# A change to a kernel

A Trainium2 kernel in raw Bass. Each change is traced through the code before it is run; then its result is given, and at the end why.

## The kernel

This version passes the check below. Parts that the changes do not touch are left out, as marked.

~~~python
import concourse.bass as bass
from concourse import mybir
from contextlib import ExitStack, contextmanager
import numpy as np
F32 = mybir.dt.float32
BF16 = mybir.dt.bfloat16
F16 = mybir.dt.float16
I32 = mybir.dt.int32
U32 = mybir.dt.uint32
ALU = mybir.AluOpType
ACT = mybir.ActivationFunctionType
AX = mybir.AxisListType
NB = 64
S = 33
# ... lines 15 to 24 left out
class Chain:
    def __init__(self, eng, sem):
        self.eng, self.sem, self.n, self.at = eng, sem, 0, None
    def __call__(self, ins):
        ins.then_inc(self.sem, 1)
        self.n += 1
        self.eng.wait_ge(self.sem, self.n if self.at is None else self.at + self.n)
# ... lines 32 to 38 left out
        self.at = None
        self.n = start + count * per
class Hold:
    def __init__(self, eng, passed):
        self.eng, self.passed = eng, passed
    def __call__(self, sem, value):
        self.eng.wait_ge(sem, value)
# ... lines 46 to 51 left out
def sbuf(nc, ctx, name, shape, dt=F32):
    return ctx.enter_context(nc.sbuf_tensor(unique(nc, name), shape, dt))
def psum(nc, ctx, name, shape, dt=F32):
# ... lines 55 to 59 left out
def stage(nc, names):
    Retired.entered += 1
    number = Retired.entered
    held = ExitStack()
    sems = [held.enter_context(nc.semaphore(unique(nc, n))) for n in names.split()]
    yield sems
    for s in sems:
        nc.gpsimd.sem_clear(s)
    for last, old in [r for r in Retired.waiting if r[0] < number]:
        old.close()
    Retired.waiting = [r for r in Retired.waiting if r[0] >= number] + [(Retired.entered, held)]
# ... lines 71 to 78 left out
LNU = [424, 424, 424, 420, 420]
# ... lines 80 to 85 left out
def layernorm(nc, cst, src, dst, gain=None, shift=None, fetch=()):
    with ExitStack() as ctx:
# ... lines 88 to 91 left out
        rstd = sbuf(nc, ctx, "rstd", [128, n, LNU[0]], F32)
        (centered, copied, squared_act, squared_dve, var_ready, logged, rstd_ready, scaled, shifted, fetched) = ctx.enter_context(
            stage(nc, "centered copied squared_act squared_dve var_ready logged rstd_ready scaled shifted fetched"))
# ... lines 95 to 112 left out
        def _(pe):
            def center(c):
                nc.tensor.matmul(cen(c), cst["cen"], part(src, c), start=True, stop=True).then_inc(centered, 1)
            def var(c):
# ... lines 117 to 123 left out
            var(0)
            center(3)
            var(1)
            center(4)
            for c in range(2, n):
                var(c)
# ... lines 130 to 132 left out
        def _(act):
            def square(c):
                act.wait_ge(centered, c + 1)
                nc.scalar.activation(squares(c), cen(c), ACT.Square).then_inc(squared_act, 1)
            def root(c):
                act.wait_ge(var_ready, c + 1)
                r = rstd[:, c, 0:LNU[c]]
                nc.scalar.activation(r, var_ps[:, c % 3, 0:LNU[c]], ACT.Ln, bias=cst["eps"]).then_inc(logged, 1)
                act.wait_ge(logged, c + 1)
                nc.scalar.activation(r, r, ACT.Exp, scale=-0.5).then_inc(rstd_ready, 1)
            nc.scalar.preload_act_table_set("natural_log_exp_and_others")
# ... lines 144 to 150 left out
        def _(dve):
# ... lines 152 to 156 left out
            def scale(c):
                dve.wait_ge(rstd_ready, c + 1)
                d, x, r = part(dst, c), cen(c), rstd[:, c, 0:LNU[c]]
                if gain is None:
# ... lines 161 to 169 left out
def layernorm_twice(nc, cst, src, once, twice, gain, shift, cols, fetch):
    with ExitStack() as ctx:
# ... lines 172 to 175 left out
        rstd = sbuf(nc, ctx, "rstd", [128, n, 2, LNU[0]], F32)
        eps2 = sbuf(nc, ctx, "eps2", [128, 1], F32)
        (cols_loaded, eps2_set, centered, copied, squared_act, squared_dve, var_ready, logged, logged_twice, rstd_ready, scaled,
         scaled_twice, shifted, fetched) = ctx.enter_context(
            stage(nc, "cols_loaded eps2_set centered copied squared_act squared_dve var_ready logged logged_twice rstd_ready scaled "
# ... lines 181 to 199 left out
        def _(pe):
            def center(c):
                nc.tensor.matmul(cen(c), cst["cen"], part(src, c), start=True, stop=True).then_inc(centered, 1)
            def var(c):
# ... lines 204 to 210 left out
            var(0)
            center(3)
            var(1)
            center(4)
            for c in range(2, n):
                var(c)
# ... lines 217 to 219 left out
        def _(act):
            def square(c):
                act.wait_ge(centered, c + 1)
                nc.scalar.activation(squares(c), cen(c), ACT.Square).then_inc(squared_act, 1)
            def root(c):
                act.wait_ge(var_ready, c + 1)
                v, r = var_ps[:, c % 3, 0:LNU[c]], rstd[:, c, :, 0:LNU[c]]
                nc.scalar.activation(r[:, 0, :], v, ACT.Ln, bias=cst["eps"]).then_inc(logged, 1)
                nc.scalar.activation(r[:, 1, :], v, ACT.Ln, scale=1.0 + EPS, bias=eps2[:, :]).then_inc(logged_twice, 1)
                act.wait_ge(logged, c + 1)
                act.wait_ge(logged_twice, c + 1)
                nc.scalar.activation(r, r, ACT.Exp, scale=-0.5).then_inc(rstd_ready, 1)
            nc.scalar.preload_act_table_set("natural_log_exp_and_others")
# ... lines 233 to 243 left out
        def _(dve):
# ... lines 245 to 249 left out
            def scale(c):
                dve.wait_ge(rstd_ready, c + 1)
                r = rstd[:, c, :, 0:LNU[c]]
# ... lines 253 to 262 left out
def tokenize(nc, cst, constants, mdct_dram, frames_dram, hT):
    with ExitStack() as ctx:
# ... lines 265 to 269 left out
        (mdct_loaded, const_loaded, framed, kept, blanked) = ctx.enter_context(stage(nc, "mdct_loaded const_loaded framed kept blanked"))
        loaded = ctx.enter_context(stage(nc, " ".join(f"loaded{c}" for c in range(NCH))))
# ... lines 272 to 314 left out
SQ = 13
SEQS = [13, 13, 13, 13, 12]
NSC = len(SEQS)
SCW = SQ * S
NI = NL * NSC
LAST = NI - NSC
# ... lines 321 to 327 stand in the diff
    l, c = j // NSC, j % NSC
    return l, c * SCW, SEQS[c] * S
def by_seq(ap):
    return ap.rearrange("p (b s) -> p b s", s=S)
def mamba_lstm(nc, cst, w_dram, cw_dram, lstm_dram, xn, m, hT, norm):
    with ExitStack() as ctx:
        def sb(name, shape, dt=F32):
            return sbuf(nc, ctx, name, shape, dt)
        w = sb("w", [128, NL, MWID])
        cw = sb("cw", [128, DCV, DIN])
        norm([(w[:, 0, :], w_dram[0]), (cw[:, :, :], cw_dram[0].unsqueeze(0).broadcast_to([128, DCV, DIN]))])
        wt = sb("wt", [128, 2, DCV, DIN])
        diag = sb("diag", [128, NL, 2, 128])
# ... lines 341 to 357 stand in the diff
        var = sb("var", [128, SCW])
        rstd = sb("rstd", [128, SCW])
        Bs = sb("Bs", [128, NBS, BG, SCW])
        Cs = sb("Cs", [128, NBS, BG, SCW])
        dBu = sb("dBu", [128, 2, 2 * SCW])
        hst = sb("hst", [128, HR, 2 * SCW])
# ... lines 364 to 373 left out
        bc_rows = nc.dram_tensor(unique(nc, "bc_rows"), [3, 2 * DST, SCW], F32, kind="Internal").ap()
        dA = psum(nc, ctx, "dA", [128, 2, 2 * BANK], F32)
        py = psum(nc, ctx, "py", [128, 2, BANK], F32)
        side = psum(nc, ctx, "side", [128, BANK], F32)
        gate_ps = psum(nc, ctx, "gate_ps", [128, BANK], F32)
        pre = gate_ps[:, 0:4 * NB].rearrange("p (g b) -> p g b", b=NB)
        act3 = gate_ps[:, 4 * NB:7 * NB].rearrange("p (g b) -> p g b", b=NB)
        (w_loaded, cw_loaded, l_loaded, l_zeroed, ones_set, edge_set, built_first, built, chain, x_ready, u_raw, z_ready, z_raw, u_gated,
# ... lines 382 to 389 stand in the diff
            stage(nc, "wop_ready wop_kept cent_ready cent_kept sq_ready var_ready var_kept var_logged rstd_ready m_scaled m_done"))
        (diag_ready, bias_set, lw_ready, gates_ready, gated, prods_ready, c_ready, tc_ready, r_ready, hs_kept, fused, fused_added) = ctx.enter_context(
            stage(nc, "diag_ready bias_set lw_ready gates_ready gated prods_ready c_ready tc_ready r_ready hs_kept fused fused_added"))
        b_loaded = ctx.enter_context(stage(nc, " ".join(f"b_loaded{k}" for k in range(NBS))))
        c_loaded = ctx.enter_context(stage(nc, " ".join(f"c_loaded{k}" for k in range(NBS))))
        block = ctx.enter_context(nc.Block())
        def W(l, name, a=0, n=None):
            at, width = MW[name]
            return w[:, l, at + a:at + (width if n is None else a + n)]
        def source(j):
            l, at, n = item(j)
# ... lines 401 to 403 left out
        def bank(j, what):
            if j == 0 and what in ("d0", "d1"):
                return py[:, int(what[1]), :]
            if j < 2 and what in ("x1", "z0"):
                return py[:, 0 if what == "x1" else 1, :]
            return gate_ps[:, :] if j < 2 and what == "z1" else side[:, :]
        @block.sync
        def _(sp):
# ... lines 412 to 418 left out
            def store(j):
                l, at, n = item(j)
                sp.wait_ge(xd_done, j + 1)
                sp.dma_start(bc_rows[j % 3, :, 0:n], xd[DTR:DTR + 2 * DST, j % 2, 0:n]).then_inc(rows_stored, 16)
            def rows(j, first, k):
                l, at, n = item(j)
# ... lines 425 to 434 left out
            for j in range(NI):
                l, at, n = item(j)
# ... lines 437 to 451 left out
        def _(pe):
            def mm(out, weight, moving, **kw):
                return nc.tensor.matmul(out, weight, moving, **kw)
            def project(j, k):
                l, at, n = item(j)
                if k == 3 or k == 5:
                    h = (k - 3) // 2
                    if h == 0:
# ... lines 460 to 463 left out
                        elif j >= 1:
# ... lines 465 to 469 left out
                        if j >= 2:
                            pe.wait_ge(d_read, 2 * j)
                    elif j == 1:
                        pe.wait_ge(d_read, 1)
                    elif j >= 2:
                        pe.wait_ge(u_raw, 2 * j - 3)
                    for r in range(DCV):
                        if j == 0 and h == 0:
                            pe.wait_ge(built_first, r + 1)
                        o = by_seq(bank(j, f"x{h}")[:, 0:n])[:, :, r:S]
# ... lines 480 to 482 left out
                if k == 7 or k == 8:
                    h = k - 7
                    if j == 1:
                        if h == 0:
                            pe.wait_ge(d_read, 2)
                        else:
                            pe.wait_ge(z_gated, 1)
                    elif j >= 2:
# ... lines 491 to 494 left out
                    mm(bank(j, f"z{h}")[:, 0:n], W(l, "wi", DIN + h * 128, 128), source(j), start=True,
# ... lines 496 to 503 left out
            def delta(j, h):
                l, at, n = item(j)
                if h == 0:
# ... lines 507 to 510 left out
                    if j >= 3:
                        pe.wait_ge(var_kept, j - 2)
                elif j == 0:
                    pe.wait_ge(z_gated, 1)
                else:
                    pe.wait_ge(d_read, 2 * j + 1)
                mm(bank(j, f"d{h}")[:, 0:n], W(l, "dw", h * 128, 128)[0:DTR + 2 * DST + 1, :], xd[:, j % 2, 0:n],
                   start=True, stop=True).then_inc(d_ready, 1)
            def back(j, k):
                l, at, n = item(j)
                if k == 12:
                    pe.wait_ge(xd_done, min(j + 4, NI))
                    pe.wait_ge(d_read, 2 * min(j + 3, NI))
                    if j >= 1:
                        pe.wait_ge(var_kept, j)
# ... lines 526 to 563 left out
            def fuse(c):
                l, at, n = item(LAST + c)
# ... lines 566 to 569 left out
                elif c >= 1:
# ... lines 571 to 575 left out
            def add(g):
                j, k = g // DST, g % DST
                l, at, n = item(j)
# ... lines 579 to 598 left out
            for g in range(NI * DST):
# ... lines 600 to 604 left out
                if (k == 6 or k == (2 if j else 3)) and j < LSTM_ITEMS:
# ... lines 606 to 610 left out
                elif j >= 1:
                    back(j - 1, k)
                elif k in (12, 15):
# ... lines 614 to 616 left out
                if k == 14 and j + 1 < LSTM_ITEMS:
# ... lines 618 to 624 left out
        def _(act):
            a = nc.scalar.activation
            link = Chain(act, chain)
            def opened(j):
                l, at, n = item(j)
                for h in range(2):
                    act.wait_ge(x_ready, 2 * j + h + 1)
                    last = a(u[:, j, h, 0:n], bank(j, f"x{h}")[:, 0:n], ACT.Silu, bias=W(l, "cb", h, 1))
                last.then_inc(u_gated, 1)
                for h in range(2):
                    act.wait_ge(z_ready, 2 * j + h + 1)
                    last = a(sz[:, j, h, 0:n], bank(j, f"z{h}")[:, 0:n], ACT.Silu)
                last.then_inc(z_gated, 1)
            def project(j, k):
                l, at, n = item(j)
                b = j % 2
                if k == 7 or k == 8:
                    h = k - 7
                    if h == 0 and j >= 2:
                        act.wait_ge(y_added, DST * (j - 2) + 1)
                        act.wait_ge(du_done, j - 1)
                    act.wait_ge(x_ready, 2 * j + h + 1)
                    a(u[:, b, h, 0:n], side[:, 0:n], ACT.Identity, bias=W(l, "cb", h, 1)).then_inc(u_raw, 1)
# ... lines 648 to 651 left out
                    a(sz[:, j % 3, 0, 0:n], side[:, 0:n], ACT.Copy).then_inc(z_raw, 1)
                if k == 11:
                    nc.scalar.preload_act_table_set("silu_and_others")
                    act.wait_ge(u_raw, 2 * j - 2)
                    a(u[:, b, :, 0:n], u[:, b, :, 0:n], ACT.Silu).then_inc(u_gated, 1)
                    act.wait_ge(z_raw, j - 1)
# ... lines 658 to 664 stand in the diff
                        act.wait_ge(rows_stored, 16 * (j - 1))
                        act.wait_ge(d_ready, 2 * (j - 1))
                    a(xd[0:64, b, 0:n], side[0:64, 0:n], ACT.Copy).then_inc(xd_done, 1)
            def delta(j, k):
                l, at, n = item(j)
                if k == 3 or k == 4:
                    h = k - 3
# ... lines 672 to 702 stand in the diff
                    act.wait_ge(cent_ready, j + 1)
                    if j >= 1:
                        act.wait_ge(var_ready, j)
                        act.wait_ge(m_scaled, j)
                    a(sq[:, 0:n], side[:, 0:n], ACT.Square).then_inc(sq_ready, 1)
                    a(cent[:, 0:n], side[:, 0:n], ACT.Copy).then_inc(cent_kept, 1)
                if k == 2:
                    act.wait_ge(var_ready, j + 1)
                    a(var[:, 0:n], side[:, 0:n], ACT.Copy).then_inc(var_kept, 1)
                if k == 8:
                    act.wait_ge(var_logged, j + 1)
                    a(rstd[:, 0:n], rstd[:, 0:n], ACT.Exp, scale=-0.5).then_inc(rstd_ready, 1)
                if k == 12:
                    act.wait_ge(m_scaled, j + 1)
                    a(m[:, at:at + n], m[:, at:at + n], ACT.Identity, bias=W(l, "b")).then_inc(m_done, 1)
# ... lines 718 to 723 left out
            def lstm_gates(t):
# ... lines 725 to 727 left out
                for g in range(3):
                    a(act3[:, g, :], pre[:, g, :], ACT.Tanh, scale=0.5, bias=lb[:, 2, g:g + 1])
                a(cz[:, 0, :], pre[:, 3, :], ACT.Tanh, bias=lb[:, 0, 3:4]).then_inc(gated, 1)
# ... lines 731 to 739 left out
            def decay(g):
                j, k = g // DST, g % DST
                l, at, n = item(j)
                if k == 0:
                    act.wait_ge(dt_done, j + 1)
                if g >= 2:
                    act.wait_ge(h_ready, g - 1)
                for h in range(2):
                    o = by_seq(dA[:, g % 2, h * n:h * n + n])[:, :, 1:S]
                    last = a(o, by_seq(dt[:, j % 2, h, 0:n])[:, :, 1:S], ACT.Exp,
                             scale=negA[:, l, h * DST + k:h * DST + k + 1])
                last.then_inc(dA_ready, 1)
            def constants(l):
                link(a(negA[:, l, :], W(l, "alog"), ACT.Exp))
                link(a(negA[:, l, :], negA[:, l, :], ACT.Copy, scale=-1.0))
# ... lines 755 to 768 stand in the diff
            act.wait_ge(bias_set, 1)
            a(lb[:, 2, :], lb[:, 0, :], ACT.Copy, scale=0.5).then_inc(lw_ready, 1)
            constants(0)
            act.wait_ge(dA_zeroed, 1)
            decay(0)
            decay(1)
            nc.scalar.preload_act_table_set("silu_and_others")
            opened(1)
            nc.scalar.preload_act_table_set("exp_and_others")
# ... lines 778 to 784 left out
            for g in range(NI * DST):
                j, k = g // DST, g % DST
                l, at, n = item(j)
# ... lines 788 to 790 left out
                if j < LSTM_ITEMS:
# ... lines 792 to 795 left out
                if j < LSTM_ITEMS:
                    if k in (2, 6, 10) and g != 2:
                        lstm_gates(t + (k - 2) // 4)
                    if k in (4, 8, 12):
                        lstm_keep(t + (k - 4) // 4)
                if j + 1 < NI and k in (3, 4, 5):
# ... lines 802 to 814 stand in the diff
                    if j == 0:
                        act.wait_ge(w_loaded, 16 * (NL - 1))
                    constants(j + 1)
                if j == 0 and k == 15:
                    keep_centered_weights(0)
                if j == 1 and k == 1:
                    keep_centered_weights(1)
# ... lines 822 to 828 stand in the diff
        def _(dve):
            v = nc.vector
            for r in reversed(range(DCV)):
                v.tensor_tensor(wt[:, 0, r, :], W(0, "wi", 0, DIN), cw[:, r, :], ALU.mult).then_inc(built_first, 1)
            v.memset(xd[DTR + 2 * DST:DTR + 2 * DST + 1, :, :], 1.0).then_inc(ones_set, 1)
            v.memset(dA[:, :, :], 0.0).then_inc(dA_zeroed, 1)
# ... lines 835 to 850 stand in the diff
                    dve.wait_ge(dBu_ready, DST * (j - 1))
                v.tensor_tensor(du[:, j % 2, :, 0:n], dt[:, j % 2, :, 0:n], u[:, j % 2, :, 0:n], ALU.mult).then_inc(du_done, 1)
            def gate(j):
                l, at, n = item(j)
                dve.wait_ge(y_added, DST * (j + 1))
                dve.wait_ge(z_gated, j + 1)
# ... lines 857 to 859 left out
            def back(j):
                l, at, n = item(j)
                dve.wait_ge(rstd_ready, j + 1)
                dve.wait_ge(cent_kept, j + 1)
                v.scalar_tensor_tensor(out=m[:, at:at + n], in0=cent[:, 0:n], scalar=W(l, "g"), in1=rstd[:, 0:n],
                                       op0=ALU.mult, op1=ALU.mult).then_inc(m_scaled, 1)
# ... lines 866 to 883 left out
            def fuse(c):
                l, at, n = item(LAST + c)
# ... lines 886 to 888 left out
            def scan(g):
                j = g // DST
                l, at, n = item(j)
# ... lines 892 to 897 left out
            def weigh(g):
                j, k = g // DST, g % DST
                l, at, n = item(j)
# ... lines 901 to 907 left out
            for g in range(NI * DST):
# ... lines 909 to 912 left out
                if j < LSTM_ITEMS:
# ... lines 914 to 933 left out
        def _(pool):
            g_ = nc.gpsimd
            def build(l, r):
                if l >= 1:
                    pool.wait_ge(cw_loaded, 16 * l)
                    pool.wait_ge(w_loaded, 16 * (NL - 1))
# ... lines 940 to 947 stand in the diff
            g_.tensor_tensor(lb[:, 0, :], lb[:, 0, :], lb[:, 1, :], ALU.add).then_inc(bias_set, 1)
            for g in range(NI * DST):
                j, k = g // DST, g % DST
                l, at, n = item(j)
                q = g // BG
                if k == 0:
                    pool.wait_ge(du_done, j + 1)
                if k == 10:
                    if j + 1 < NI:
                        pool.wait_ge(du_done, j + 2)
                    if j >= 2:
                        pool.wait_ge(m_scaled, j - 1)
# ... lines 960 to 963 left out
                g_.tensor_tensor(dBu[:, g % 2, 0:2 * n].rearrange("p (a n) -> p a n", a=2), du[:, j % 2, :, 0:n],
# ... lines 965 to 967 left out
AT = 2 * S
# ... lines 969 to 975 left out
def channel_attention(nc, cst, a, x, hT, norm):
    with ExitStack() as ctx:
        def sb(name, shape, dt=F32):
            return sbuf(nc, ctx, name, shape, dt)
# ... lines 980 to 1001 left out
        (qk_made, v_made, qk_kept, v_kept, squared, summed, r_ready, normed, scored, exped, weighed, attended, out_kept, projected,
         added, dc, ac) = ctx.enter_context(
            stage(nc, "qk_made v_made qk_kept v_kept squared summed r_ready normed scored exped weighed attended out_kept projected "
# ... lines 1005 to 1059 left out
        def _(act):
            link = Chain(act, ac)
            def exp(u):
# ... lines 1063 to 1065 left out
                nc.scalar.activation(sc[:, u % 2, :, :].rearrange("p s n -> p (s n)"), ps[:, u % 2, :], ACT.Exp).then_inc(exped, 1)
            def square(u):
# ... lines 1068 to 1070 left out
                nc.scalar.activation(sq[:, :, :, :], qk[:, u % 2, :, :, :], ACT.Square).then_inc(squared, 1)
            def keep_v(u):
# ... lines 1073 to 1075 left out
                nc.scalar.activation(vT[:, u % 4, :], pv[:, 0:UW], ACT.Identity, bias=cols[:, 0:1]).then_inc(v_kept, 1)
# ... lines 1077 to 1081 left out
            def root(u):
                act.wait_ge(summed, u + 1)
                link(nc.scalar.activation(r[:, u % 2, :], r[:, u % 2, :], ACT.Ln))
                nc.scalar.activation(r[:, u % 2, :], r[:, u % 2, :], ACT.Exp, scale=-0.5).then_inc(r_ready, 1)
            nc.scalar.preload_act_table_set("natural_log_exp_and_others")
# ... lines 1087 to 1157 left out
def frame_attention(nc, cst, a, x, hT, norm):
    with ExitStack() as ctx:
        def sb(name, shape, dt=F32):
            return sbuf(nc, ctx, name, shape, dt)
# ... lines 1162 to 1178 left out
        (q_made, k_made, v_made, q_kept, k_kept, v_kept, scored, read, centered, exped, p_ready, turned, pT_ready, out_ready, out_added,
         dc) = ctx.enter_context(
            stage(nc, "q_made k_made v_made q_kept k_kept v_kept scored read centered exped p_ready turned pT_ready out_ready out_added "
# ... lines 1182 to 1241 left out
        def _(act):
            def keep(u):
                for to, p, made, kept in ((qT, pq, q_made, q_kept), (kT, pk, k_made, k_kept)):
# ... lines 1245 to 1247 left out
                    nc.scalar.activation(to[:, u % 2, :], p[:, 0:UW], ACT.Copy, scale=D ** -0.5 if to is qT else 1.0).then_inc(kept, 1)
# ... lines 1249 to 1252 left out
            def exp(u):
                act.wait_ge(centered, u + 1)
                for j in range(GB):
                    last = nc.scalar.activation(sc[:, u % 2, j, :], sc[:, u % 2, j, :], ACT.Exp, bias=mx[:, u % 2, j:j + 1],
# ... lines 1257 to 1263 left out
            nc.scalar.preload_act_table_set("natural_log_exp_and_others")
# ... lines 1265 to 1307 left out
        def sb(name, shape, dt=F32):
            return sbuf(nc, ctx, name, shape, dt)
# ... lines 1310 to 1316 left out
class PrepareTaps:
    def __init__(self, nc, ctx, taps, a):
        def sb(name, shape, dt=F32):
            return sbuf(nc, ctx, name, shape, dt)
# ... lines 1321 to 1328 left out
        self.loaded, self.exped, self.dc = ctx.enter_context(stage(nc, "loaded exped dve_chain"))
# ... lines 1330 to 1335 left out
    def act(self, act, j):
        if j == 0:
# ... lines 1338 to 1340 left out
            self.nc.scalar.activation(self.dt[:, :], log_dt, ACT.Exp)
            self.nc.scalar.activation(L, L, ACT.Exp).then_inc(self.exped, 1)
# ... lines 1343 to 1396 left out
class RecurTaps:
    def __init__(self, nc, ctx, taps):
        self.nc, self.taps = nc, taps
        (self.dc,) = ctx.enter_context(stage(nc, "taps_chain"))
# ... lines 1401 to 1427 left out
def state_space(nc, cst, taps, x, hT):
    with ExitStack() as ctx:
        diag = sbuf(nc, ctx, "diag", [128, PE_TAPS, 128])
        y = sbuf(nc, ctx, "y", [128, NT])
        py = psum(nc, ctx, "py", [128, 8, BANK])
        (diag_ready, summed, dc) = ctx.enter_context(stage(nc, "diag_ready summed dve_chain"))
# ... lines 1434 to 1464 left out
class Expert:
    def __init__(self, nc, ctx, a, key, E, K, bias):
# ... lines 1467 to 1472 left out
        if bias:
# ... lines 1474 to 1478 left out
def first_of_largest(v, link, iota, low, src, cand, mx, first, oh, full):
# ... lines 1480 to 1487 left out
    link(v.tensor_tensor(oh, low[:, 0:E].unsqueeze(1).broadcast_to(full), over(first), ALU.is_equal))
def moe(nc, cst, a, key, x, out, pre, F, act_fn, prob, capacity=None, code=None, shared=None, beside=None, late=False):
# ... lines 1490 to 1498 left out
    iota, iota16, low, index, tri, trash = (cst[n] for n in ("iota", "iota16", "low", "index", "tri", "trash"))
# ... lines 1500 to 1504 left out
    with ExitStack() as ctx:
        def sb(name, shape, dt=F32):
            return sbuf(nc, ctx, name, shape, dt)
# ... lines 1508 to 1517 left out
        w_loaded = ctx.enter_context(stage(nc, " ".join(f"w_loaded{j}" for j in range(UN))))
# ... lines 1519 to 1521 left out
        with ExitStack() as c1:
# ... lines 1523 to 1549 left out
            if code is not None:
                wr, cb, DR = code
                r = s1("r", [DR, NT])
            if shared is not None:
# ... lines 1554 to 1557 left out
            (r_ready, r_kept, rows_turned, rows_kept, rows_stored, logits_ready, up, h_ready, down, base_kept, b2_ready) = c1.enter_context(
                stage(nc, "r_ready r_kept rows_turned rows_kept rows_stored logits_ready up h_ready down base_kept b2_ready"))
            (dc, exp_ready, exped, combined, counted, e_ready, e_turned, eid_ready, r_marked, t_marked, p_marked, b_marked,
             inverted) = c1.enter_context(
                stage(nc, "dve_chain exp_ready exped combined counted e_ready e_turned eid_ready r_marked t_marked p_marked b_marked inverted"))
# ... lines 1563 to 1570 left out
            def _(sp):
                for g, (t0, t1) in enumerate(groups):
# ... lines 1573 to 1579 left out
            def _(pe):
# ... lines 1581 to 1586 left out
                def logits(t):
                    lhs, rhs = (x, pre.w[:, :]) if code is None else (r, cb[:, :])
                    return nc.tensor.matmul(L[0:TT, t // per, t % per * E:(t % per + 1) * E], tile(lhs)[:, t, :], rhs,
                                            start=True, stop=True, skip_group_check=True)
                for g in range(NG):
                    if code is not None:
# ... lines 1593 to 1595 left out
                if code is not None:
# ... lines 1597 to 1602 left out
                if shared is not None:
# ... lines 1604 to 1623 left out
                if shared is not None:
# ... lines 1625 to 1629 left out
                pe.wait_ge(e_ready, 1)
# ... lines 1631 to 1640 left out
            def _(act):
# ... lines 1642 to 1646 left out
                if beside is not None:
                    beside.load(act)
                if shared is not None:
                    nc.scalar.activation(b2s[:, :], cb2, ACT.Copy, scale=SHARED_SCALE).then_inc(b2_ready, 1)
                for g in range(NG):
                    if code is not None:
# ... lines 1653 to 1656 left out
                if shared is not None:
                    nc.scalar.preload_act_table_set("silu_and_others")
                    act.wait_ge(b2_ready, 1)
                    def keep_base(c):
                        act.wait_ge(down, c + 1)
                        nc.scalar.activation(base[:, c * SHW:(c + 1) * SHW], P[:, c % 2, 0:SHW], ACT.Identity, scale=SHARED_SCALE,
                                             bias=b2s[:, :]).then_inc(base_kept, 1)
                    for c in range(NSH):
# ... lines 1665 to 1667 left out
                        for f in range(FS):
                            last = nc.scalar.activation(hid[:, c % 2, f, :], Q[:, c % 3, f * SHW:(f + 1) * SHW], ACT.Silu, bias=cb1[:, f:f + 1])
# ... lines 1670 to 1673 left out
                    nc.scalar.preload_act_table_set("natural_log_exp_and_others")
                act.wait_ge(exp_ready, 1)
                t = cand[:, :, :] if prob else gate[1][:, :]
                nc.scalar.activation(t, t, ACT.Exp).then_inc(exped, 1)
# ... lines 1678 to 1682 left out
            def _(dve):
# ... lines 1684 to 1689 left out
                if code is None:
# ... lines 1691 to 1693 left out
                first_of_largest(v, link, iota, low, l[:, :, :], cand[:, :, :], mx[:, 0, :], first[:, :], oh[0][:, :, :], full)
                by_e = "p e t -> p t e"
                if K == 2:
                    link(v.scalar_tensor_tensor(out=left[:, :, :], in0=oh[0][:, :, :], scalar=-1e30, in1=l[:, :, :],
                                                op0=ALU.mult, op1=ALU.add))
                    first_of_largest(v, link, iota, low, left[:, :, :], cand[:, :, :], mx[:, 1, :], first[:, :], oh[1][:, :, :], full)
# ... lines 1700 to 1715 left out
                if capacity is None:
# ... lines 1717 to 1731 left out
                if capacity is not None:
# ... lines 1733 to 1739 left out
                v.tensor_scalar(ef[:, :], ef[:, :], float(E - 1), None, ALU.min).then_inc(e_ready, 1)
                if capacity is not None:
# ... lines 1742 to 1764 left out
                share = [gate[0][:, :] if capacity is None else keepg[:, 0, :], gate[1][:, :] if K == 2 else None]
# ... lines 1766 to 1786 left out
        with ExitStack() as c1:
# ... lines 1788 to 1797 left out
            if beside is not None:
                beside.place(c1)
            (turned, xT_ready, up, h_ready, down, y_ready, shares_turned, shares_kept) = c1.enter_context(
                stage(nc, "turned xT_ready up h_ready down y_ready shares_turned shares_kept"))
            (weighed, added_up, dc) = c1.enter_context(stage(nc, "weighed added_up dve_chain"))
            loaded = [s.sem for s in cst["y_back"]] if late else c1.enter_context(stage(nc, " ".join(f"loaded{g}" for g in range(NG))))
# ... lines 1804 to 1813 left out
            def _(sp):
# ... lines 1815 to 1817 left out
                if not late:
                    for j in range(NTILE - UN, NTILE):
                        sp.wait_ge(*through(given, j))
                    for g, (t0, t1) in enumerate(groups):
# ... lines 1822 to 1825 left out
            def _(pool):
# ... lines 1827 to 1837 left out
                if late:
                    for j in range(NTILE - UN, NTILE):
                        pool.wait_ge(*through(given, j))
                    for g, (t0, t1) in enumerate(groups):
# ... lines 1842 to 1845 left out
            def _(pe):
# ... lines 1847 to 1885 left out
                for j in range(NTILE + back):
# ... lines 1887 to 1894 left out
                    if beside is not None and j < NTILE:
# ... lines 1896 to 1966 left out
            def _(act):
                def hidden(j):
# ... lines 1969 to 1971 left out
                    for f in range(FC):
                        last = nc.scalar.activation(eh[:, j % 3, f, :], ph[:, j % 2, f * ST:(f + 1) * ST], act_fn,
                                                    bias=wb[:, j % UN, W1 + W2 + f:W1 + W2 + f + 1])
# ... lines 1975 to 1989 left out
def moe_pair(nc, cst, a, key, x, out, pre, F, act_fn, code, shared, beside):
# ... lines 1991 to 1999 left out
    iota, iota16, low, index, tri, trash = (cst[n] for n in ("iota", "iota16", "low", "index", "tri", "trash"))
# ... lines 2001 to 2003 left out
    with ExitStack() as ctx:
        def sb(name, shape, dt=F32):
            return sbuf(nc, ctx, name, shape, dt)
# ... lines 2007 to 2019 left out
        with ExitStack() as c1:
# ... lines 2021 to 2087 left out
            def _(pe):
# ... lines 2089 to 2174 left out
                pe.wait_ge(e_ready, 1)
# ... lines 2176 to 2187 left out
            def _(act):
# ... lines 2189 to 2204 left out
                def keep_base(c):
                    act.wait_ge(down, c + 1)
                    nc.scalar.activation(base[:, c * SHW:(c + 1) * SHW], P[:, c % 2, 0:SHW], ACT.Identity, scale=SHARED_SCALE,
                                         bias=b2s[:, :]).then_inc(base_kept, 1)
# ... lines 2209 to 2226 left out
            def _(dve):
# ... lines 2228 to 2257 left out
                v.tensor_scalar(ef[:, :], ef[:, :], float(E - 1), None, ALU.min).then_inc(e_ready, 1)
# ... lines 2259 to 2295 left out
        with ExitStack() as c1:
# ... lines 2297 to 2474 left out
            def _(act):
                def hidden(j):
# ... lines 2477 to 2479 left out
                    for f in range(FC):
                        last = nc.scalar.activation(eh[:, j % 3, f, :], ph[:, j % 2, f * ST:(f + 1) * ST], act_fn,
                                                    bias=wb[:, j % UN, W1 + W2 + f:W1 + W2 + f + 1])
# ... lines 2483 to 2500 left out
def switch_dense(nc, cst, a, x, hT, wr, rb, keep_t, b2, we, sel, beside):
# ... lines 2502 to 2505 left out
    iota, low, tri = (cst[n] for n in ("iota", "low", "tri"))
    with ExitStack() as ctx:
        def sb(name, shape, dt=F32):
            return sbuf(nc, ctx, name, shape, dt)
# ... lines 2510 to 2547 left out
        before, each = (turned[0:TT, b, 0:NTT * E] for b in range(2))
# ... lines 2549 to 2623 left out
        def _(act):
# ... lines 2625 to 2631 left out
            nc.scalar.activation(cand[:, :, :], cand[:, :, :], ACT.Exp).then_inc(exped, 1)
# ... lines 2633 to 2660 left out
        def _(dve):
# ... lines 2662 to 2688 left out
            v.tensor_tensor(oh[:, :, :], low[:, 0:E].unsqueeze(1).broadcast_to(full), over(first[:, :]), ALU.is_equal).then_inc(oh_ready, 1)
# ... lines 2690 to 2735 left out
def two_layer_parts(nc, ctx, x, w1, b1, w2, b2, out, F, terms):
# ... lines 2737 to 2741 left out
    def attach(block):
# ... lines 2743 to 2774 left out
        def _(dve):
            for t in terms:
                nc.vector.tensor_tensor(out[:, :], out[:, :], t[:, :], ALU.add).then_inc(summed, 1)
                dve.wait_ge(summed, 1 if t is terms[0] else 2)
# ... lines 2779 to 2814 left out
PERB = 6
# ... lines 2816 to 2820 left out
def lstm_experts(nc, cst, a, weights, x, hT, norm):
    with ExitStack() as ctx:
        def sb(name, shape, dt=F32):
            return sbuf(nc, ctx, name, shape, dt)
# ... lines 2825 to 2829 left out
        wi, wh, scale = weights
        xs = sb("xs", [128, 2, TS, BP], F16)
        with ExitStack() as c1:
            w = sbuf(nc, c1, "w", [128, LE])
            rb = sbuf(nc, c1, "rb", [AT, LE])
            bias = sbuf(nc, c1, "b", [128, 6 * PERB])
# ... lines 2836 to 2850 left out
        py = psum(nc, ctx, "py", [128, BANK])
# ... lines 2852 to 2854 left out
        seeded, gates_ready, activated, c_ready, tc_ready, h_ready, high_ready, parts_ready, hw_ready = [s16[2 * i:2 * i + 2] for i in range(9)]
# ... lines 2856 to 2860 left out
        def col(z, e):
            bank, c = pair(z, e)
# ... lines 2863 to 2879 left out
        def _(pe):
# ... lines 2881 to 2886 left out
            def product(q, t, u, z_, e, wp, rhs):
                bank, c = col(z_, e)
                return nc.tensor.matmul(pg[q][:, bank, c:c + CB], (wh if u else wi)[:, wp, q * HE + e, GO[z_] * D:(GO[z_] + 1) * D], rhs,
                                        start=False, stop=False, skip_group_check=True)
            def gates(q, t):
# ... lines 2892 to 2898 left out
                if t >= 1:
                    pe.wait_ge(high_ready[q], t)
# ... lines 2901 to 2928 left out
        def _(act):
# ... lines 2930 to 2936 left out
            for t in range(TS):
                for q in range(2):
# ... lines 2939 to 2951 left out
                    elif t + q >= 1:
                        act.wait_ge(high_ready[1 - q], t + q)
                    a(tc[:, 0:HC], z[:, q, 4, :], ACT.Tanh).then_inc(tc_ready[q], 1)
        @block.vector
        def _(dve):
# ... lines 2957 to 2973 left out
            for t in range(TS):
                for q in range(2):
# ... lines 2976 to 2987 left out
                    if t + 1 < TS:
                        v.tensor_tensor(hs[:, q, 0, :], z[:, q, 2, :], tc[:, 0:HC], ALU.mult).then_inc(high_ready[q], 1)
                        dve.wait_ge(high_ready[q], t + 1)
# ... lines 2991 to 3011 left out
        self.nc, self.cst = nc, cst
        self.w, self.scale = (wi, wh), scale
# ... lines 3014 to 3055 left out
        link, v, mx, row, k, kf, scale = self.link, self.nc.vector, self.mx, self.row, self.k, self.kf, self.scale
# ... lines 3057 to 3107 left out
def prepare_experts(nc, cst, tables, x, w, rb, wT, xs, bias, bz, scale, bo, hT):
# ... lines 3109 to 3112 left out
    with ExitStack() as ctx:
        def sb(name, shape, dt=F32):
            return sbuf(nc, ctx, name, shape, dt)
# ... lines 3116 to 3130 left out
        iota, low = cst["iota"][0:AT, :], cst["low"][0:AT, :]
# ... lines 3132 to 3149 left out
        def _(act):
# ... lines 3151 to 3154 left out
            nc.scalar.activation(gate[1][:, :], gate[1][:, :], ACT.Exp).then_inc(exped, 1)
# ... lines 3156 to 3210 left out
        at = i % HH // HD * HD
# ... lines 3212 to 3238 left out
        cst[n] = t[:, :]
    def norm(fetch=()):
        layernorm(nc, cst, hT, xn, fetch=fetch)
# ... lines 3242 to 3256 left out
def lay_out_rest(I, f):
# ... lines 3258 to 3287 left out
    for q in range(2):
        for z in range(4):
            for e in range(HE):
                bank, c = pair(z, e)
# ... lines 3292 to 3317 left out
        cst, constants = {}, []
# ... lines 3319 to 3342 left out
        at, width = MW[name]
# ... lines 3344 to 3378 left out
~~~

## The check

Each version is built for the chip and then run in the instruction-level simulator with its race detector on. The run must end, and the outputs must be finite and agree with the reference within bounds. A version can fail by a data race, a semaphore race, a deadlock, NaN or inf, wrong values, a read of memory that it has not written, or a refusal by the build. The simulator fills memory that was never written with NaN and refuses most reads of bytes that still belong to an earlier tile.

## Change 1, to the kernel above

~~~diff
--- before.py
+++ after.py
@@ -321,7 +321,10 @@
 BG, NBS = 2, 4
 NGR = DST // BG
 HR = 5
-SER_A, SER_B, SER_C = 0.5673937377696069, -0.44049436669574327, 0.8059644831764592
+KAPPA = 2.0 ** -26
+BELOW_ONE = 1.0 - 2.0 ** -22
+CAP = 40.0
+LOG_KAPPA = -26 * 0.6931471805599453
 PER_ITEM = 3
 LSTM_ITEMS = S // PER_ITEM
 def item(j):
@@ -341,17 +344,16 @@
         wop = sb("wop", [128, NL, 2, 128])
         cen = sb("cen", [128, 128])
         negA = sb("negA", [128, NL, 2 * DST])
-        edge = sb("edge", [128, 2])
+        edge = sb("edge", [128, 5])
         u = sb("u", [128, 2, 2, SCW])
         sz = sb("sz", [128, 3, 2, SCW])
         dt = sb("dt", [128, 2, 2, SCW])
         du = sb("du", [128, 2, 2, SCW])
         xd = sb("xd", [DTR + 2 * DST + 1, 2, SCW])
+        mag = sb("mag", [128, 2, SCW])
         e = sb("e", [128, 2, SCW])
-        ser = sb("ser", [128, 2, SCW])
-        ln = sb("ln", [128, 2, SCW])
+        low = sb("low", [128, 2, SCW])
         pos = sb("pos", [128, 2, SCW])
-        small = sb("small", [128, 2, SCW], mybir.dt.int8)
         yz = sb("yz", [128, 2, SCW])
         cent = sb("cent", [128, SCW])
         sq = sb("sq", [128, SCW])
@@ -382,8 +384,8 @@
          z_gated, xd_ready, xd_done, rows_stored) = ctx.enter_context(
             stage(nc, "w_loaded cw_loaded l_loaded l_zeroed ones_set edge_set built_first built act_chain x_ready u_raw z_ready z_raw u_gated "
                       "z_gated xd_ready xd_done rows_stored"))
-        (d_ready, e_abs, d_read, e_ready, ser_ready, ln_ready, marked, ser_done, patched, dt_done, du_done) = ctx.enter_context(
-            stage(nc, "d_ready e_abs d_read e_ready ser_ready ln_ready marked ser_done patched dt_done du_done"))
+        (d_ready, mag_ready, d_read, e_ready, capped, w_ready, sq_w_ready, ln_ready, low_logged, low_ready, high_ready, dt_done, du_done) = ctx.enter_context(
+            stage(nc, "d_ready mag_ready d_read e_ready capped w_ready sq_w_ready ln_ready low_logged low_ready high_ready dt_done du_done"))
         (dA_zeroed, dBu_ready, dA_ready, h_ready, weighed, y_added, y_gated) = ctx.enter_context(
             stage(nc, "dA_zeroed dBu_ready dA_ready h_ready weighed y_added y_gated"))
         (wop_ready, wop_kept, cent_ready, cent_kept, sq_ready, var_ready, var_kept, var_logged, rstd_ready, m_scaled, m_done) = ctx.enter_context(
@@ -658,7 +660,7 @@
                     a(sz[:, j % 3, 0, 0:n], sz[:, j % 3, 0, 0:n], ACT.Silu)
                     act.wait_ge(z_ready, 2 * j + 2)
                     a(sz[:, j % 3, 1, 0:n], side[:, 0:n], ACT.Silu).then_inc(z_gated, 1)
-                    nc.scalar.preload_act_table_set("exp_and_others")
+                    nc.scalar.preload_act_table_set("exp_and_others" if j - 2 < LSTM_ITEMS - 1 else "natural_log_exp_and_others")
                 if k == 14:
                     act.wait_ge(xd_ready, j + 1)
                     if j >= 2:
@@ -672,31 +674,33 @@
                     act.wait_ge(d_ready, 2 * j + h + 1)
                     if j >= 1:
                         act.wait_ge(dt_done, j)
-                    a(e[:, h, 0:n], bank(j, f"d{h}")[:, 0:n], ACT.Abs).then_inc(e_abs, 1)
+                    a(mag[:, h, 0:n], bank(j, f"d{h}")[:, 0:n], ACT.Abs).then_inc(mag_ready, 1)
                     a(pos[:, h, 0:n], bank(j, f"d{h}")[:, 0:n], ACT.Relu).then_inc(d_read, 1)
                 if k == 4:
-                    act.wait_ge(e_abs, 2 * j + 2)
-                    a(e[:, :, 0:n], e[:, :, 0:n], ACT.Exp, scale=-1.0).then_inc(e_ready, 1)
+                    act.wait_ge(mag_ready, 2 * j + 2)
+                    a(e[:, :, 0:n], mag[:, :, 0:n], ACT.Exp, scale=-1.0).then_inc(e_ready, 1)
                 if k == 5:
+                    a(low[:, :, 0:n], mag[:, :, 0:n], ACT.Relu, scale=-1.0, bias=edge[:, 4:5]).then_inc(capped, 1)
+                    act.wait_ge(capped, j + 1)
+                    a(low[:, :, 0:n], low[:, :, 0:n], ACT.Exp, scale=-1.0, bias=edge[:, 4:5]).then_inc(w_ready, 1)
+                    act.wait_ge(w_ready, j + 1)
+                    a(low[:, :, 0:n], low[:, :, 0:n], ACT.Square, scale=KAPPA, bias=edge[:, 1:2]).then_inc(sq_w_ready, 1)
+            def steps(j, k):
+                l, at, n = item(j)
+                if k == 7:
+                    act.wait_ge(sq_w_ready, j + 1)
+                    a(low[:, :, 0:n], low[:, :, 0:n], ACT.Ln, bias=edge[:, 2:3]).then_inc(low_logged, 1)
                     act.wait_ge(e_ready, j + 1)
-                    a(ser[:, :, 0:n], e[:, :, 0:n], ACT.Square, scale=SER_A, bias=edge[:, 0:1]).then_inc(ser_ready, 1)
-                    a(small[:, :, 0:n], e[:, :, 0:n], ACT.Relu, scale=-4000.0, bias=edge[:, 1:2]).then_inc(marked, 1)
-            def logs(j, d):
-                if d is None or d < NI - 2:
-                    nc.scalar.preload_act_table_set("natural_log")
-                elif d == NI - 2:
-                    nc.scalar.preload_act_table_set("natural_log_exp_and_others")
-                if j is not None:
-                    l, at, n = item(j)
-                    a(ln[:, :, 0:n], e[:, :, 0:n], ACT.Ln, bias=1.0).then_inc(ln_ready, 1)
-                if d is not None:
-                    l, at, n = item(d)
-                    act.wait_ge(var_kept, d + 1)
-                    if d >= 1:
-                        act.wait_ge(m_scaled, d)
-                    a(rstd[:, 0:n], var[:, 0:n], ACT.Ln, bias=cst["eps"]).then_inc(var_logged, 1)
-                if d is None or d < NI - 2:
-                    nc.scalar.preload_act_table_set("exp_and_others")
+                    a(e[:, :, 0:n], e[:, :, 0:n], ACT.Ln, bias=edge[:, 0:1]).then_inc(ln_ready, 1)
+                if k == 8:
+                    act.wait_ge(low_logged, j + 1)
+                    a(low[:, :, 0:n], low[:, :, 0:n], ACT.Exp, scale=-0.5, bias=edge[:, 3:4]).then_inc(low_ready, 1)
+            def logs(d):
+                l, at, n = item(d)
+                act.wait_ge(var_kept, d + 1)
+                if d >= 1:
+                    act.wait_ge(m_scaled, d)
+                a(rstd[:, 0:n], var[:, 0:n], ACT.Ln, bias=cst["eps"]).then_inc(var_logged, 1)
             def back(j, k):
                 l, at, n = item(j)
                 if k == 0:
@@ -755,14 +759,14 @@
                 for h in range(2):
                     a(diag[:, l, h, :], cst["ident"], ACT.Copy, scale=W(l, "dp", h, 1)).then_inc(diag_ready, 1)
             nc.scalar.preload_act_table_set("silu_and_others")
-            act.wait_ge(edge_set, 1)
+            act.wait_ge(edge_set, 5)
             opened(0)
             nc.scalar.preload_act_table_set("natural_log_exp_and_others")
             project(0, 14)
             for k in (3, 4, 5):
                 delta(0, k)
-            l, at, n = item(0)
-            a(ln[:, :, 0:n], e[:, :, 0:n], ACT.Ln, bias=1.0).then_inc(ln_ready, 1)
+            for k in (7, 8):
+                steps(0, k)
             act.wait_ge(l_loaded, 112)
             a(whh[:, :, :, :], whh[:, :, :, :], ACT.Copy, scale=0.5).then_inc(lw_ready, 1)
             a(fw[:, 1, :], fw[:, 1, :], ACT.Copy, scale=0.5).then_inc(lw_ready, 1)
@@ -802,13 +806,19 @@
                     delta(j + 1, k)
                 if j + 2 < NI:
                     project(j + 2, k)
-                if k == 7 and (j + 1 < NI or j >= 2):
-                    logs(j + 1 if j + 1 < NI else None, j - 2 if j >= 2 else None)
+                if k == 7 and j < LSTM_ITEMS:
+                    nc.scalar.preload_act_table_set("natural_log_exp_and_others")
+                if k in (7, 8) and j + 1 < NI:
+                    steps(j + 1, k)
+                if k == 7 and j >= 2:
+                    logs(j - 2)
+                if k == 9 and j < LSTM_ITEMS:
+                    nc.scalar.preload_act_table_set("exp_and_others")
                 if j == NI - 1 and k == 10:
                     back(NI - 2, 0)
                 if j == NI - 1 and k == 13:
                     back(NI - 2, 2)
-                    logs(None, NI - 2)
+                    logs(NI - 2)
                 if j == NI - 1 and k == 14:
                     back(NI - 2, 8)
                 if j < NL - 1 and k == 9:
@@ -822,7 +832,7 @@
             back(NI - 2, 12)
             for k in (0, 2):
                 back(NI - 1, k)
-            logs(None, NI - 1)
+            logs(NI - 1)
             for k in (8, 12):
                 back(NI - 1, k)
         @block.vector
@@ -835,16 +845,12 @@
             v.memset(cz[:, 1, :], 0.0)
             def soften(j):
                 l, at, n = item(j)
-                dve.wait_ge(ser_ready, j + 1)
-                t = ser[:, :, 0:n]
-                v.scalar_tensor_tensor(out=t, in0=t, scalar=SER_C, in1=e[:, :, 0:n], op0=ALU.add, op1=ALU.mult).then_inc(ser_done, 1)
                 dve.wait_ge(ln_ready, j + 1)
-                dve.wait_ge(marked, j + 1)
-                dve.wait_ge(ser_done, j + 1)
-                v.copy_predicated(ln[:, :, 0:n], small[:, :, 0:n], t).then_inc(patched, 1)
-                dve.wait_ge(patched, j + 1)
                 dve.wait_ge(d_read, 2 * j + 2)
-                v.tensor_tensor(dt[:, j % 2, :, 0:n], pos[:, :, 0:n], ln[:, :, 0:n], ALU.add).then_inc(dt_done, 1)
+                v.tensor_tensor(e[:, :, 0:n], pos[:, :, 0:n], e[:, :, 0:n], ALU.add).then_inc(high_ready, 1)
+                dve.wait_ge(low_ready, j + 1)
+                dve.wait_ge(high_ready, j + 1)
+                v.tensor_tensor(dt[:, j % 2, :, 0:n], e[:, :, 0:n], low[:, :, 0:n], ALU.max).then_inc(dt_done, 1)
                 dve.wait_ge(dt_done, j + 1)
                 dve.wait_ge(u_gated, j + 1)
                 if j >= 2:
@@ -940,8 +946,8 @@
                 if l >= 2:
                     pool.wait_ge(x_ready, 2 * NSC * (l - 1))
                 g_.tensor_tensor(wt[:, l % 2, r, :], W(l, "wi", 0, DIN), cw[:, r, :], ALU.mult).then_inc(built, 1)
-            g_.memset(edge[:, 0:1], SER_B)
-            g_.memset(edge[:, 1:2], 4000.0 / 32).then_inc(edge_set, 1)
+            for at, value in enumerate((BELOW_ONE, KAPPA / 2, -KAPPA * KAPPA / 6, LOG_KAPPA, CAP)):
+                g_.memset(edge[:, at:at + 1], value).then_inc(edge_set, 1)
             g_.memset(whh[:, :, :, :], 0.0).then_inc(l_zeroed, 1)
             g_.tensor_tensor(cen[:, :], cst["ident"], cst["avg"], ALU.subtract)
             pool.wait_ge(l_loaded, 112)
~~~

### Trace

1. Hunks in diff order.
- Constants: `SER_*` go; `KAPPA`, `BELOW_ONE`, `CAP`, `LOG_KAPPA` arrive.
- SBUF: `edge` goes from 2 to 5 columns; `ser`, `ln`, `small` go; `mag`, `low` arrive.
- Semaphores: the second stage goes from 11 to 13 names.
- ACT `project` k==11: the table set loaded at its end depends on j.
- ACT `delta`: `mag`, `e`, `pos`, `low`. New `steps`: `low` and `e`. `logs` takes one argument and loads no table.
- ACT preamble: `edge_set` wait of 5, and `steps(0, 7)`, `steps(0, 8)`.
- ACT loop: `steps(j + 1, k)` at k 7 and 8, `logs(j - 2)`, table loads at 7 and 9, and tail calls.
- DVE `soften`: two tensor_tensors replace three operations.
- Pool: five memsets of `edge`.

2. Space and names. `SCW` = 13*33 = 429. `ser` and `ln` (2*429*4 bytes each) become `mag` and `low` of the same size; `small` frees 858 bytes and `edge` adds 12. SBUF shrinks. The 13 targets and the 13 names in the string agree in order, `d_ready mag_ready d_read e_ready capped w_ready sq_w_ready ln_ready low_logged low_ready high_ready dt_done du_done`. The five printed stage strings plus eight load semaphores give about 69.

3. `edge`: is any column read before it is written? Pool increments `edge_set` once per memset, five in all; ACT executes `act.wait_ge(edge_set, 5)` before `opened(0)` and thus before `delta(0, 5)` and `steps(0, 7)`. Five is the whole sum, so no subset can meet it. The columns are 0 BELOW_ONE, 1 KAPPA/2, 2 -KAPPA²/6, 3 LOG_KAPPA, 4 CAP. Reads: Relu and first Exp use 4, Square uses 1, Ln of `low` uses 2, last Exp uses 3, Ln of `e` uses 0. All match.

4. Arithmetic. Relu gives max(40-|x|, 0); Exp with scale -1 and bias 40 gives w = exp(min(|x|, 40)). Square gives K²(w+1/2)²; Ln adds -K²/6; Exp of -0.5·ln + ln K gives 1/sqrt((w+1/2)²-1/6). Since 1/log(1+1/w) = w + 1/2 - 1/(12w) + ..., this is log1p(exp(-|x|)). At x = 0 it is 1/sqrt(2.0833) = 0.6928 against 0.6931.
The high value is relu(x) + ln(e + 1 - 2^-22), a hair below softplus (at x = 0: 0.693147 less 1.2e-7). The maximum picks high for x >= 0 and for moderate negatives, and low where e is tiny and high rounds to about -2.4e-7.
Overflow? w tops at 2.35e17; times 2^-26 is 3.5e9, squared 1.23e19, below 2^64. The smallest Ln operand is 2^-52·2.08 = 4.6e-16, positive. No NaN or inf arises.

5. ACT chain, first trip j = 0. k=3: `mag_ready` 1, `d_read` 1. k=4: `mag_ready` 2, `d_read` 2, then `act.wait_ge(mag_ready, 2)` and Exp into `e`, `e_ready` 1. k=5: the Relu reads `mag` after that same wait, `capped` 1, wait 1, Exp, `w_ready` 1, wait 1, Square, `sq_w_ready` 1. `steps(0,7)` waits 1, Ln, `low_logged` 1; waits `e_ready` 1, Ln of `e`, `ln_ready` 1. `steps(0,8)` waits 1, `low_ready` 1. Every in-place read-after-write has its wait. A middle trip, item 6 (made in j = 5): waits of `mag_ready` 14 and `capped`, `sq_w_ready`, `low_logged` 7. Last, item 14, made in j = 13: 30 and 15. In j = 14 `j + 1 < NI` is false, so no item 15.

6. DVE `soften(j)`: `ln_ready` j+1 and `d_read` 2j+2 cover both inputs of the first add; it writes `e` in place. `high_ready` j+1 and `low_ready` j+1 cover the maximum. Both operands are SBUF float32 over 128 partitions starting at 0, so the quadrants agree and the operation is legal.
Can ACT overwrite `e`, `low`, `pos` or `mag` for item j+1 too early? `delta` waits `dt_done` j (its own j) before any write of that item; `dt_done` follows the maximum, which followed `low_ready`, `ln_ready` and `high_ready`. The reads of `mag` by Exp and Relu precede the waits on `e_ready` and `capped` behind those counts. Closed. The write of `dt` slot j%2 still follows `ln_ready` j+1, whose Ln is issued at k=7 of item j-1, after all decays of item j-2 in ACT's strict FIFO.

7. Removed pieces: `marked`, `patched`, `ser_done`, `ser_ready`, `e_abs` lose increments and waits together in the printed lines. PE still releases the d banks on `d_read`, from the Relu issued after the Abs. `edge_set` has one printed waiter.

8. Possible deadlock: `low_ready` now comes at ACT k=8, where the former `ln_ready` came at k=7. If DVE ran `soften(j + 1)` ahead of scan k=8 while ACT needed that scan first through `act.wait_ge(h_ready, g - 1)`, there would be a cycle. The DVE loop's call site is left out. What is printed: Pool at k==10 waits `du_done` j+2 and `m_scaled` j-1 together. `m_scaled` comes from DVE `back`, which needs `rstd_ready` from ACT's `back` branch `if k == 8:`. So at Pool's k=10 DVE is expected to have passed work that already hangs on an ACT k=8 instruction, which suits `soften` standing somewhere before scan 10. Then ACT reaching k=8 needs only earlier scans. Nothing printed shows a cycle; the site itself stays unseen.
In the preamble `steps(0, ...)` waits for nothing from DVE.

9. Table sets. At j < 11, `natural_log_exp_and_others` is active from k=7 to k=9, and in j = 10 from k=11 on (12-2 = 10 is not below 10), while `lstm_keep` runs at k 8 and 12. If it holds a Tanh (its body is left out), is that a miss? The Trainium skill's ScalarE page warns that a miss gives garbage, but states that a compiler pass puts a load before every activation that needs one, which makes a preload a matter of time. For Exp and Ln the set has both. From j = 11 there is no load at k=7, but the k==11 block leaves the natural set active, and the later silu blocks restore it. At the tail `logs(NI-2)` and `logs(NI-1)` find Ln and Exp in it.

10. `logs(j - 2)` at k=7 runs for j = 2..14, d = 0..12; d = 13 and 14 come in the tail. `var_logged` thus reaches 15 in order, with the same `var_kept` and `m_scaled` waits. The dropped `l, at, n = item(0)` feeds no printed line before the loop sets them again.

11. Weighing. No fault is established. The residual risks are the unseen `soften` call site (D) and, less, Tanh under the other table set (F). The riskiest new access is DVE's read of `low` in the maximum, closed by `dve.wait_ge(low_ready, j + 1)`, with its overwrite held by `act.wait_ge(dt_done, j)`. The forecast is a pass.

Verdict before the run: it passes the check (chance of passing: 83 in 100).

### Result

The version passed the check. It also gave the right result on a Trainium2 chip.

## Why change 1 passed

A near version produced NaN or inf:

~~~text
NonfiniteError: dt.float32@mag_291_set:[[858, 128], [1, 858]]_acted has 6458 nonfinite elements, 5.880317599067599%
~~~

From that version to this one (the hunks that bear on the fault; 2 others are left out):

~~~diff
--- before.py
+++ after.py
@@ -322,7 +322,8 @@
 NGR = DST // BG
 HR = 5
-KAPPA = 2.0 ** -20
+KAPPA = 2.0 ** -26
 BELOW_ONE = 1.0 - 2.0 ** -22
-LOG_KAPPA = -20 * 0.6931471805599453
+CAP = 40.0
+LOG_KAPPA = -26 * 0.6931471805599453
 PER_ITEM = 3
 LSTM_ITEMS = S // PER_ITEM
@@ -344,5 +345,5 @@
         cen = sb("cen", [128, 128])
         negA = sb("negA", [128, NL, 2 * DST])
-        edge = sb("edge", [128, 4])
+        edge = sb("edge", [128, 5])
         u = sb("u", [128, 2, 2, SCW])
         sz = sb("sz", [128, 3, 2, SCW])
@@ -680,5 +681,7 @@
                     a(e[:, :, 0:n], mag[:, :, 0:n], ACT.Exp, scale=-1.0).then_inc(e_ready, 1)
                 if k == 5:
-                    a(low[:, :, 0:n], mag[:, :, 0:n], ACT.Exp).then_inc(w_ready, 1)
+                    a(low[:, :, 0:n], mag[:, :, 0:n], ACT.Relu, scale=-1.0, bias=edge[:, 4:5]).then_inc(capped, 1)
+                    act.wait_ge(capped, j + 1)
+                    a(low[:, :, 0:n], low[:, :, 0:n], ACT.Exp, scale=-1.0, bias=edge[:, 4:5]).then_inc(w_ready, 1)
                     act.wait_ge(w_ready, j + 1)
                     a(low[:, :, 0:n], low[:, :, 0:n], ACT.Square, scale=KAPPA, bias=edge[:, 1:2]).then_inc(sq_w_ready, 1)
@@ -944,5 +947,5 @@
                     pool.wait_ge(x_ready, 2 * NSC * (l - 1))
                 g_.tensor_tensor(wt[:, l % 2, r, :], W(l, "wi", 0, DIN), cw[:, r, :], ALU.mult).then_inc(built, 1)
-            for at, value in enumerate((BELOW_ONE, KAPPA / 2, -KAPPA * KAPPA / 6, LOG_KAPPA)):
+            for at, value in enumerate((BELOW_ONE, KAPPA / 2, -KAPPA * KAPPA / 6, LOG_KAPPA, CAP)):
                 g_.memset(edge[:, at:at + 1], value).then_inc(edge_set, 1)
             g_.memset(whh[:, :, :, :], 0.0).then_inc(l_zeroed, 1)
~~~

The easiest place to break was finite range: `low` must hold exp(|x|), and nothing printed bounds `mag`, the Abs of a projection.

The near version ran `a(low[:, :, 0:n], mag[:, :, 0:n], ACT.Exp)` uncapped. An fp32 exponential overflows above about 88.7. The message names an acted result of `mag` with shape 858 by 128: 858 is two halves of 429 columns, and 6458 of 109824 elements is 5.88%. The other Exp that reads `mag` has `scale=-1.0` and cannot overflow on nonnegative input, so the uncapped Exp is the one.

The passing version first forms max(40 - |x|, 0) with `ACT.Relu, scale=-1.0, bias=edge[:, 4:5]`, then takes Exp of 40 minus that. The exponent is min(|x|, 40) and w is at most about 2.35e17. With KAPPA at 2^-26 the square is at most about 1.23e19, finite in fp32. Column 4 is filled with `CAP` by Pool's memset before ACT reads it.

The deciding rule, fp32 range, is arithmetic; the message shows the breach. No run of the cap with the older KAPPA of 2^-20 is shown.

The trace in hindsight. The forecast was right. Step 4 decided it: the cap bounds w, the scaled square stays at 1.23e19 and the smallest Ln operand is about 4.6e-16; all recompute.



The count of 69 semaphores, the waits of 14 and 7, and the table-set switch at item 10 also hold. Steps 5 and 10 take NI as 15, although NL is not printed, so the last waits of 30 and 15 hold only if it is. Step 6 relies on unprinted `decay` calls, step 8 on the unprinted `soften` call site, step 9 on the body of `lstm_keep`. The pass settles the deadlock and wrong-value doubts for this check; the right chip result also supports the table-set reading.

To carry over. When a softplus is rebuilt from an exponential of a magnitude, bound the exponent before the Exp and carry that bound through each scale and square, since a later maximum cannot be counted on to undo an inf already written.
